# A change to a kernel

A Trainium2 kernel in Tile for eight cores. Each change is traced through the code before it is run; then its result is given, and at the end why.

## The inputs

From the reference program:

~~~python
kernel_name = 'mk_decoder_postln_d1_seqx_r4_ec7d72'
~~~

The reference program's inputs, by name, type and shape, before any split over the cores:

~~~text
x: bfloat16 [16, 256, 512]
ctx_2048: bfloat16 [16, 256, 512]
L0_attn_Wq: bfloat16 [512, 512]
L0_attn_bq: bfloat16 [512]
L0_attn_Bq: bfloat16 [16, 512]
L0_attn_Aq: bfloat16 [512, 16]
L0_attn_Wk: bfloat16 [512, 512]
L0_attn_bk: bfloat16 [512]
L0_attn_Bk: bfloat16 [16, 512]
L0_attn_Ak: bfloat16 [512, 16]
L0_attn_Wv: bfloat16 [512, 512]
L0_attn_bv: bfloat16 [512]
L0_attn_Bv: bfloat16 [16, 512]
L0_attn_Av: bfloat16 [512, 16]
L0_attn_Wo: bfloat16 [512, 512]
L0_attn_bo: bfloat16 [512]
L0_attn_Bo: bfloat16 [16, 512]
L0_attn_Ao: bfloat16 [512, 16]
L0_xattn_Wq: bfloat16 [256, 256]
L0_xattn_bq: bfloat16 [256]
L0_xattn_Wk: bfloat16 [256, 256]
L0_xattn_bk: bfloat16 [256]
L0_xattn_Wv: bfloat16 [256, 256]
L0_xattn_bv: bfloat16 [256]
L0_xattn_Wo: bfloat16 [256, 256]
L0_xattn_bo: bfloat16 [256]
L0_ffn_w_gating: bfloat16 [2, 512, 2048]
L0_ffn_w_linear: bfloat16 [2048, 512]
~~~

## The kernel

This version passes the check below.

~~~python
from collections import deque
import numpy as np
from concourse import mybir
AF = mybir.ActivationFunctionType
OP = mybir.AluOpType
AX = mybir.AxisListType
F32 = mybir.dt.float32
BF = mybir.dt.bfloat16
FH = mybir.dt.float16
I16 = mybir.dt.int16
CORES = ("core_a", "core_b", "hbm")
def input_shard_spec():
    return {
        "x": (CORES, None, None),
        "ctx_2048": (CORES, None, None),
        "L0_ffn_w_gating": (None, None, CORES),
        "L0_ffn_w_linear": (CORES, None),
    }
def _consts():
    c = np.zeros((128, 135), np.float32)
    c[:, 0:128] = np.eye(128)
    for p in range(128):
        if p % 32 == 0:
            c[p, 128] = 1.0
        c[p, 129 + (1 if p % 32 >= 16 else 0)] = 1.0
        if p < 64:
            c[p, 131 + p // 16] = 0.5
    return c
def kernel(tc, ins, outs):
    nc = tc.nc
    out = outs[0]
    P = 128
    SA_SCALE = 32.0 ** -0.5
    XA_SCALE = 0.25
    RNE_BF = 1.5 * 2.0 ** 27
    RNE_FH = 1.5 * 2.0 ** 30
    RNE_SUB = 1.5 * 2.0 ** 14
    SUB = 2.0 ** -6
    table = nc.inline_tensor(_consts(), name="ktable")
    with tc.sbuf_pool(name="per", bufs=1) as per, \
         tc.sbuf_pool(name="wk", bufs=2) as wk, \
         tc.psum_pool(name="pss", bufs=2) as pss, \
         tc.psum_pool(name="psm", bufs=4) as psm:
        wpool = tc.sbuf_pool(name="mid", bufs=1)
        wt = wpool.__enter__()
        def mtile(shape=(128, 512), dt=F32):
            return psm.tile(list(shape), dt, tag="m", name="m")
        xn = wk.tile([P, 4, 512], BF, tag="r2", name="xn")
        nc.sync.dma_start(out=xn[:], in_=ins["x"][:, :, :].flatten_outer_dims().rearrange("(c p) d -> p c d", p=P))
        tab = per.tile([P, 135], F32, name="tab")
        nc.scalar.dma_start(out=tab[:], in_=table[:])
        wn = {}
        an = wt.tile([P, 4, 64], BF, name="an")
        bmat = wt.tile([P, 512], BF, name="bmat")
        brow = wt.tile([8, P], BF, name="brow")
        brow2 = wt.tile([12, P], BF, name="brow2")
        amat = {n: wt.tile([P, 512], BF, name="am" + n) for n in "qkvo"}
        nc.vector.memset(bmat[64:128, :], 0.0)
        for n in "qkvo":
            nc.vector.memset(amat[n][64:128, :], 0.0)
        wqk = wk.tile([P, 2, 4, 512], BF, tag="big", name="wqk", bufs=4)
        wvo = wk.tile([P, 2, 4, 512], BF, tag="big", name="wvo", bufs=4)
        for i, n in enumerate("qkvo"):
            wn[n] = (wqk if i < 2 else wvo)[:, i % 2, :, :]
        def load_w(eng, n):
            eng.dma_start(out=wn[n], in_=ins["L0_attn_W" + n][:, :].rearrange("(c p) d -> p c d", p=P))
        def load_ab(eng, n):
            i = "qkvo".index(n)
            eng.dma_start(out=an[:, :, 16 * i:16 * i + 16], in_=ins["L0_attn_A" + n][:, :].rearrange("(p f) r -> p f r", p=P))
            eng.dma_start(out=bmat[16 * i:16 * i + 16, :], in_=ins["L0_attn_B" + n][:, :])
        def load_b(eng, tile, nm, r0, k):
            eng.dma_start(out=tile[r0:r0 + k, :], in_=ins[nm][:].rearrange("(c p) -> c p", p=P))
        load_w(nc.sync, "q")
        load_ab(nc.scalar, "q")
        load_w(nc.sync, "k")
        load_ab(nc.scalar, "k")
        load_ab(nc.gpsimd, "v")
        load_ab(nc.gpsimd, "o")
        load_b(nc.scalar, brow, "L0_attn_bq", 0, 4)
        load_b(nc.scalar, brow, "L0_attn_bk", 4, 4)
        load_w(nc.sync, "v")
        ctx = per.tile([P, 4, 512], BF, name="ctx")
        nc.sync.dma_start(out=ctx[:], in_=ins["ctx_2048"][:, :, :].flatten_outer_dims().rearrange("(c p) d -> p c d", p=P))
        xw = {}
        for i, n in enumerate("kvqo"):
            xw[n] = wt.tile([P, 2, 256], BF, name="xw" + n)
            nc.gpsimd.dma_start(out=xw[n][:], in_=ins["L0_xattn_W" + n][:, :].rearrange("(c p) d -> p c d", p=P))
        load_w(nc.sync, "o")
        for (nm, r0, k) in (("L0_xattn_bq", 0, 2), ("L0_xattn_bk", 2, 2), ("L0_xattn_bo", 4, 2), ("L0_xattn_bv", 6, 2), ("L0_attn_bv", 8, 4)):
            load_b(nc.sync, brow2, nm, r0, k)
        bob = per.tile([P, 512], BF, name="bob")
        nc.sync.dma_start(out=bob[:], in_=ins["L0_attn_bo"][:].partition_broadcast(P))
        fw = wk.tile([P, 3072], BF, tag="big", name="fw", bufs=4)
        for g in range(2):
            nc.sync.dma_start(
                out=fw[:, g * 1024:(g + 1) * 1024].rearrange("p (c h) -> p c h", c=4),
                in_=ins["L0_ffn_w_gating"][g, :, :].rearrange("(c p) h -> p c h", p=P))
        nc.sync.dma_start(out=fw[:, 2048:3072].rearrange("p (c f) -> p c f", c=2),
                          in_=ins["L0_ffn_w_linear"][:, :].rearrange("(c p) f -> p c f", p=P))
        idb = per.tile([P, P], BF, name="idb")
        nc.vector.tensor_copy(idb[:], tab[:, 0:128])
        idh = per.tile([P, P], FH, name="idh")
        nc.gpsimd.tensor_copy(idh[:], tab[:, 0:128])
        sel = per.tile([P, P], BF, name="sel")
        nc.gpsimd.tensor_copy(sel[:], tab[:, 128:129].to_broadcast([P, P]))
        mhalf = per.tile([P, 2], F32, name="mhalf")
        nc.gpsimd.memset(mhalf[:], -0.5)
        nmx = [per.tile([P, 2, 4, 32], BF, name=f"nmx{i}") for i in range(3)]
        for t in nmx:
            nc.gpsimd.memset(t[:], 0.0)
        xv = [per.tile([P, 4, 16, 17], FH, name=f"xv{b}") for b in range(2)]
        va = [wt.tile([P, 2, 16, 33], FH, name=f"sav{b}") for b in range(2)]
        for b in range(2):
            nc.gpsimd.memset(va[b][:, :, :, 32:33], 1.0)
            nc.gpsimd.memset(xv[b][:, :, :, 16:17], 1.0)
        wall = per.tile([P, 8, 3072], BF, name="wall")
        def quant_weights():
            for i in range(3):
                w = fw[:, i * 1024:(i + 1) * 1024]
                fa = wt.tile([P, 1024], BF, tag="sapT", name="fa", bufs=3)
                fb = wt.tile([P, 1024], BF, tag="sapT", name="fb", bufs=3)
                nc.vector.tensor_scalar(fa[:].bitcast(I16), w.bitcast(I16), RNE_BF, RNE_BF, OP.add, OP.subtract)
                nc.vector.tensor_scalar(w, w, -SUB, SUB, OP.max, OP.min)
                nc.vector.tensor_scalar(w, w, RNE_SUB, RNE_SUB, OP.add, OP.subtract)
                nc.vector.tensor_scalar(fb[:], fa[:], -SUB, SUB, OP.max, OP.min)
                nc.vector.tensor_tensor(fa[:], fa[:], fb[:], OP.subtract)
                nc.vector.tensor_tensor(w, w, fa[:], OP.add)
        xT = wt.tile([P, 4, 512], BF, name="xT")
        def x_transpose(b):
            for half in range(2):
                pt = mtile([P, 2, 2, P], BF)
                for d2 in range(2):
                    for c in range(2):
                        dc = half * 2 + d2
                        nc.tensor.transpose(pt[:, d2, c, :], xn[:, b * 2 + c, dc * P:(dc + 1) * P], idb[:])
                nc.vector.tensor_copy(xT[:, half * 2:half * 2 + 2, b * 256:(b + 1) * 256], pt[:].rearrange("p a c t -> p a (c t)"))
        weT = {}
        bcol = per.tile([P, 8], F32, name="bcol")
        bcol2 = per.tile([P, 12], F32, name="bcol2")
        def lora_prep():
            pa = mtile([64, 4, P], BF)
            for f in range(4):
                nc.tensor.transpose(pa[:, f, :], an[:, f, :], idb[:])
            for i, n in enumerate("qkvo"):
                nc.vector.tensor_scalar(amat[n][0:64, :].rearrange("r (p f) -> r f p", f=4), pa[:],
                                        tab[0:64, 131 + i:132 + i], None, OP.mult)
        def weff_dc(n, dc, eng):
            if n not in weT:
                weT[n] = wt.tile([P, 4, 512], FH, name="we" + n)
            pw = mtile()
            for oc in range(4):
                nc.tensor.matmul(pw[:, oc * P:(oc + 1) * P], lhsT=wn[n][:, oc, dc * P:(dc + 1) * P], rhs=idb[:],
                                 start=(oc == 0), stop=False, skip_group_check=True)
            nc.tensor.matmul(pw[:], lhsT=bmat[:, dc * P:(dc + 1) * P], rhs=amat[n][:], start=False, stop=True, skip_group_check=True)
            if eng == "v":
                nc.vector.tensor_copy(weT[n][:, dc, :], pw[:])
            else:
                nc.scalar.copy(weT[n][:, dc, :], pw[:])
        xwT = {}
        def xweff(n, eng):
            xwT[n] = per.tile([P, 2, 256], BF, name="xwT" + n)
            pt = mtile([P, 2, 2, P], BF)
            for cc in range(2):
                for oc in range(2):
                    nc.tensor.transpose(pt[:, cc, oc, :], xw[n][:, oc, cc * P:(cc + 1) * P], idb[:])
            src, dst = pt[:].rearrange("p a b c -> p a (b c)"), xwT[n][:]
            if eng == "v":
                nc.vector.tensor_copy(dst, src)
            else:
                nc.scalar.copy(dst, src)
        def ln_stats(r2):
            st = wk.tile([P, 2, 6], F32, tag="st", name="st")
            mv = wk.tile([P, 2, 2], F32, tag="mv", name="mv")
            for c in range(2):
                nc.vector.bn_stats(st[:, c, :], r2[:, c, :])
                nc.vector.bn_aggr(mv[:, c, :], st[:, c, :])
            rs = wk.tile([P, 2], F32, tag="rs", name="rs")
            ve = wk.tile([P, 2], F32, tag="ve", name="ve")
            nc.gpsimd.tensor_scalar(ve[:], mv[:, :, 1], 1e-5, 1.0, OP.add, OP.mult)
            nc.gpsimd.tensor_tensor(rs[:], ve[:], mhalf[:], OP.pow)
            return mv, rs
        x1h = [per.tile([P, 2, 512], FH, name=f"x1h_{b}") for b in range(2)]
        x2h = [per.tile([P, 2, 512], FH, name=f"x2h_{b}") for b in range(2)]
        xb = wt.tile([P, 4, 512], FH, name="xb")
        qT = [wt.tile([P, 4, 256], FH, name=f"saq{b}") for b in range(2)]
        kT = [wt.tile([P, 4, 256], FH, name=f"sak{b}") for b in range(2)]
        def sa_qk(b, i, mt2, eng):
            n, t = "qk"[i], (qT, kT)[i][b]
            tok = slice(b * 256, (b + 1) * 256)
            pq = mtile([P, 2, 256])
            for m in range(2):
                mt = mt2 * 2 + m
                for dc in range(4):
                    nc.tensor.matmul(pq[:, m, :], lhsT=weT[n][:, dc, mt * P:(mt + 1) * P], rhs=xT[:, dc, tok],
                                     start=(dc == 0), stop=(dc == 3), skip_group_check=True)
            if eng == "v":
                nc.vector.tensor_tensor(t[:, mt2 * 2:mt2 * 2 + 2, :], pq[:],
                                        bcol[:, i * 4 + mt2 * 2:i * 4 + mt2 * 2 + 2].unsqueeze(2).to_broadcast([P, 2, 256]), OP.add)
            else:
                for m in range(2):
                    mt = mt2 * 2 + m
                    nc.scalar.activation(t[:, mt, :], pq[:, m, :], AF.Identity, bias=bcol[:, i * 4 + mt:i * 4 + mt + 1])
        def sa_v(b, kc):
            pv = mtile()
            for dc in range(4):
                nc.tensor.matmul(pv[:], lhsT=xT[:, dc, b * 256 + kc * P:b * 256 + (kc + 1) * P], rhs=weT["v"][:, dc, :],
                                 start=(dc == 0), stop=(dc == 3))
            nc.scalar.copy(va[b][:, kc, :, 0:32], pv[:].rearrange("p (h e) -> p h e", e=32))
        def sa_max(i):
            k, j0 = i // 4, i % 4
            b, g = k // 4, k % 4
            ps = [mtile([P, 2, 256]) for _ in range(2)]
            for qc in range(2):
                for jj in range(2):
                    r = slice(32 * (j0 + jj), 32 * (j0 + jj) + 32)
                    nc.tensor.matmul(ps[jj][:, qc, :], lhsT=qT[b][r, g, qc * P:(qc + 1) * P], rhs=kT[b][r, g, :],
                                     start=True, stop=True, skip_group_check=True)
            for jj in range(2):
                nc.vector.tensor_reduce(nmx[k % 3][:, :, j0 + jj, 0], ps[jj][:], axis=AX.X, op=OP.max, negate=True)
        nmT = {}
        def sa_maxT(k):
            pn = mtile([P, 2, P], BF)
            for qc in range(2):
                nc.tensor.transpose(pn[:, qc, :], nmx[k % 3][:, qc, :, :].rearrange("p j g -> p (j g)"), idb[:])
            nmT[k] = wt.tile([P, 256], BF, tag="nmT", name="nmT", bufs=2)
            nc.vector.tensor_copy(nmT[k][:], pn[:].rearrange("p a b -> p (a b)"))
        pTs = {}
        def sa_exp(k, jp):
            b, g = k // 4, k % 4
            ps = pss.tile([P, 2, 2, 256], F32, tag="s", name="s2")
            for kc in range(2):
                for jj in range(2):
                    r = slice(32 * (jp * 2 + jj), 32 * (jp * 2 + jj) + 32)
                    nc.tensor.matmul(ps[:, jj, kc, :], lhsT=kT[b][r, g, kc * P:(kc + 1) * P], rhs=qT[b][r, g, :],
                                     start=True, stop=False, skip_group_check=True)
                for jj in range(2):
                    r = slice(32 * (jp * 2 + jj), 32 * (jp * 2 + jj) + 32)
                    nc.tensor.matmul(ps[:, jj, kc, :], lhsT=sel[r, :], rhs=nmT[k][r, :],
                                     start=False, stop=True, skip_group_check=True)
            pTs[k, jp] = wt.tile([P, 2, 2, 256], BF, tag="sapT", name="sapT", bufs=3)
            nc.scalar.activation(pTs[k, jp][:], ps[:], AF.Exp, scale=SA_SCALE)
        sapo = {}
        at = [wt.tile([P, 2, 512], FH, name=f"at{b}") for b in range(2)]
        def sa_pv(k, jp):
            b, g = k // 4, k % 4
            if jp == 0:
                sapo[k] = mtile([P, 2, 4, 33])
            po, pT = sapo[k], pTs.pop((k, jp))
            for jj in range(2):
                j = jp * 2 + jj
                for qc in range(2):
                    for kc in range(2):
                        nc.tensor.matmul(po[:, qc, j, :], lhsT=pT[:, jj, kc, qc * P:(qc + 1) * P], rhs=va[b][:, kc, g * 4 + j, :],
                                         start=(kc == 0), stop=(kc == 1), skip_group_check=True)
            if jp == 1:
                rec = wk.tile([P, 2, 4, 1], F32, tag="rec", name="rec")
                nc.vector.reciprocal(rec[:], po[:, :, :, 32:33])
                nc.vector.tensor_tensor(at[b][:, :, g * P:(g + 1) * P].rearrange("p q (j e) -> p q j e", e=32), po[:, :, :, 0:32],
                                        rec[:].to_broadcast([P, 2, 4, 32]), OP.mult)
        def sa_tail(b):
            aT = wt.tile([P, 4, 256], FH, tag="aT", name="aT", bufs=2)
            for half in range(2):
                pt = mtile([P, 2, 2, P], FH)
                for d2 in range(2):
                    for qc in range(2):
                        dc = half * 2 + d2
                        nc.tensor.transpose(pt[:, d2, qc, :], at[b][:, qc, dc * P:(dc + 1) * P], idh[:])
                nc.scalar.copy(aT[:, half * 2:half * 2 + 2, :], pt[:].rearrange("p a c t -> p a (c t)"))
                yield
            r2 = wk.tile([P, 2, 512], F32, tag="r2", name="r2")
            for qc in range(2):
                py = mtile()
                for dc in range(4):
                    nc.tensor.matmul(py[:], lhsT=aT[:, dc, qc * P:(qc + 1) * P], rhs=weT["o"][:, dc, :], start=(dc == 0), stop=(dc == 3))
                nc.vector.tensor_tensor(r2[:, qc, :], py[:], xb[:, b * 2 + qc, :], OP.add)
                yield
            mv, rs = ln_stats(r2)
            for qc in range(2):
                nc.vector.tensor_scalar(x1h[b][:, qc, :], r2[:, qc, :], mv[:, qc, 0:1], rs[:, qc:qc + 1], OP.subtract, OP.mult)
        xk = [per.tile([P, 2, 512], FH, name=f"xk{b}") for b in range(2)]
        def xattn_k(b, mt):
            pk = mtile()
            for cc_ in range(2):
                nc.tensor.matmul(pk[:], lhsT=xwT["k"][:, cc_, mt * P:(mt + 1) * P], rhs=ctx[:, b * 2 + cc_, :], start=(cc_ == 0), stop=(cc_ == 1))
            nc.scalar.activation(xk[b][:, mt, :], pk[:], AF.Identity, bias=bcol2[:, 2 + mt:3 + mt])
        def xattn_v(b, s2):
            pv = mtile([P, 2, 256])
            for s in range(2):
                sc = s2 * 2 + s
                for cc_ in range(2):
                    nc.tensor.matmul(pv[:, s, :], lhsT=ctx[:, b * 2 + cc_, sc * P:(sc + 1) * P], rhs=xwT["v"][:, cc_, :],
                                     start=(cc_ == 0), stop=(cc_ == 1), skip_group_check=True)
            nc.scalar.copy(xv[b][:, s2 * 2:s2 * 2 + 2, :, 0:16], pv[:].rearrange("p s (h e) -> p s h e", e=16))
        qmb = per.tile([P, 2, 2], F32, name="qmb")
        bo2 = per.tile([P, 2], F32, name="bo2")
        xq, oT, xpT, xpo = {}, {}, {}, {}
        def xattn_q(b):
            xq[b] = wk.tile([P, 2, 2, 512], FH, tag="xq", name="xq")
            oT[b] = wk.tile([P, 4, 256], FH, tag="oT", name="oT", bufs=2)
            for mt in range(2):
                pq = mtile()
                for cc_ in range(2):
                    nc.tensor.matmul(pq[:], lhsT=xwT["q"][:, cc_, mt * P:(mt + 1) * P], rhs=x1h[b][:, cc_, :], start=(cc_ == 0), stop=(cc_ == 1))
                for ab in range(2):
                    nc.vector.tensor_scalar(xq[b][:, mt, ab, :], pq[:], tab[:, 129 + ab:130 + ab], qmb[:, mt, ab:ab + 1], OP.mult, OP.add)
                yield
        def xa_scores(s):
            i, sc = s // 4, s % 4
            b, mt, ab, jp = i // 8, i // 4 % 2, i // 2 % 2, i % 2
            if sc == 0:
                xpT[i] = wk.tile([P, 4, 2, 512], BF, tag="big", name="xpT", bufs=4)
            ps = pss.tile([P, 2, 512], F32, tag="s", name="s3")
            for jj in range(2):
                j = jp * 2 + jj
                r = slice(32 * j, 32 * j + 32)
                nc.tensor.matmul(ps[:, jj, :], lhsT=xk[b][r, mt, sc * P:(sc + 1) * P], rhs=xq[b][r, mt, ab, :], start=True, stop=True)
            nc.scalar.activation(xpT[i][:, sc, :, :], ps[:], AF.Exp, scale=XA_SCALE)
        def xa_pv(s):
            i, t = s // 4, s % 4
            b, mt, ab, jp = i // 8, i // 4 % 2, i // 2 % 2, i % 2
            if jp == 0 and t == 0:
                xpo[i // 2] = mtile([P, 4, 4, 17])
            po = xpo[i // 2]
            for jj in range(2):
                j = jp * 2 + jj
                head = mt * 8 + j * 2 + ab
                for sc in range(4):
                    nc.tensor.matmul(po[:, t, j, :], lhsT=xpT[i][:, sc, jj, t * P:(t + 1) * P], rhs=xv[b][:, sc, head, :],
                                     start=(sc == 0), stop=(sc == 3), skip_group_check=True)
            if jp == 1 and t == 3:
                rec = wk.tile([P, 4, 4, 1], F32, tag="recx", name="recx")
                nc.vector.reciprocal(rec[:], po[:, :, :, 16:17])
                nc.vector.tensor_tensor(
                    oT[b][:, :, mt * P:(mt + 1) * P].rearrange("p t (j a e) -> p t j a e", a=2, e=16)[:, :, :, ab, :],
                    po[:, :, :, 0:16], rec[:].to_broadcast([P, 4, 4, 16]), OP.mult)
        x2qT = {}
        def xa_tail(b):
            oc_ = wk.tile([P, 2, 512], FH, tag="oc", name="oc", bufs=1)
            for cc_ in range(2):
                pt = mtile([P, 4, P], FH)
                for t in range(4):
                    nc.tensor.transpose(pt[:, t, :], oT[b][:, t, cc_ * P:(cc_ + 1) * P], idh[:])
                nc.vector.tensor_copy(oc_[:, cc_, :], pt[:].rearrange("p a b -> p (a b)"))
                yield
            r2 = wk.tile([P, 2, 512], F32, tag="r2", name="r2")
            for mt in range(2):
                py = mtile()
                for cc_ in range(2):
                    nc.tensor.matmul(py[:], lhsT=xwT["o"][:, cc_, mt * P:(mt + 1) * P], rhs=oc_[:, cc_, :], start=(cc_ == 0), stop=(cc_ == 1))
                nc.vector.scalar_tensor_tensor(r2[:, mt, :], py[:], bo2[:, mt:mt + 1], x1h[b][:, mt, :], OP.add, OP.add)
                yield
            mv, rs = ln_stats(r2)
            for c in range(2):
                nc.vector.tensor_scalar(x2h[b][:, c, :], r2[:, c, :], mv[:, c, 0:1], rs[:, c:c + 1], OP.subtract, OP.mult)
            x2q = wk.tile([P, 2, 512], FH, tag="x2q", name="x2q")
            nc.vector.tensor_scalar(x2q[:].bitcast(I16), x2h[b][:].bitcast(I16), RNE_FH, RNE_FH, OP.add, OP.subtract)
            x2qT[b] = x2q
        def x2_transpose(b, late):
            xT2 = late.tile([P, 4, 256], FH, tag="xT2", name="xT2", bufs=2)
            for half in range(2):
                pt = mtile([P, 2, 2, P], FH)
                for d2 in range(2):
                    for c in range(2):
                        dc = half * 2 + d2
                        nc.tensor.transpose(pt[:, d2, c, :], x2qT[b][:, c, dc * P:(dc + 1) * P], idh[:])
                nc.vector.tensor_copy(xT2[:, half * 2:half * 2 + 2, :], pt[:].rearrange("p a c t -> p a (c t)"))
                yield
            x2qT[b] = xT2
        res = per.tile([P, 2, 2, 512], BF, name="res")
        actq = {}
        def ffn_mm(b, r, g):
            pg = mtile([P, 2, 256])
            for c in range(2):
                for f in range(4):
                    off = g * 1024 + f * 256 + c * P
                    nc.tensor.matmul(pg[:, c, :], lhsT=wall[:, r, off:off + P], rhs=x2qT[b][:, f, :],
                                     start=(f == 0), stop=(f == 3), skip_group_check=True)
                    if f % 4 == 3:
                        yield None
            yield pg
        def ffn0_up(late):
            gr = late.tile([P, 16, 256], BF, name="gr")
            f1 = late.tile([P, 16, 256], BF, name="f1")
            for r in range(8):
                for g, dst in ((0, gr), (1, f1)):
                    for pg in ffn_mm(0, r, g):
                        if pg is None:
                            yield
                    nc.vector.tensor_copy(dst[:, r * 2:r * 2 + 2, :], pg[:])
            actq["gr"], actq["f1"] = gr, f1
        def ffn0_act(late):
            gr, f1 = actq["gr"], actq["f1"]
            act = late.tile([P, 16, 256], BF, tag="act", name="act", bufs=2)
            actq[0] = act
            for r in range(4):
                s = slice(r * 4, r * 4 + 4)
                nc.scalar.activation(gr[:, s, :], gr[:, s, :], AF.Gelu_apprx_tanh)
                nc.vector.tensor_tensor(f1[:, s, :], gr[:, s, :], f1[:, s, :], OP.mult)
                nc.vector.tensor_scalar(act[:, s, :].bitcast(I16), f1[:, s, :].bitcast(I16), RNE_BF, RNE_BF, OP.add, OP.subtract)
        def ffn_up(b, late):
            act = late.tile([P, 16, 256], BF, tag="act", name="act", bufs=2)
            actq[b] = act
            for r in range(8):
                for pg0 in ffn_mm(b, r, 0):
                    if pg0 is None:
                        yield
                ge = late.tile([P, 2, 256], BF, tag="ge", name="ge", bufs=2)
                nc.scalar.activation(ge[:], pg0[:], AF.Gelu_apprx_tanh)
                for pg1 in ffn_mm(b, r, 1):
                    if pg1 is None:
                        yield
                ar = late.tile([P, 2, 256], BF, tag="ar", name="ar", bufs=2)
                nc.vector.tensor_tensor(ar[:], pg1[:], ge[:], OP.mult)
                nc.vector.tensor_scalar(act[:, r * 2:r * 2 + 2, :].bitcast(I16), ar[:].bitcast(I16), RNE_BF, RNE_BF, OP.add, OP.subtract)
        def ffn_down(b, c):
            py = mtile()
            for hc in range(16):
                r, k = hc // 2, hc % 2
                nc.tensor.matmul(py[:], lhsT=actq[b][:, hc, c * P:(c + 1) * P], rhs=wall[:, r, 2048 + k * 512:2048 + (k + 1) * 512],
                                 start=(hc == 0), stop=(hc == 15))
                if hc % 2 == 1:
                    yield
            r2 = wk.tile([P, 512], F32, tag="r3", name="r3")
            nc.vector.tensor_tensor(r2[:], py[:], x2h[b][:, c, :], OP.add)
            st = wk.tile([P, 6], F32, tag="st3", name="st3")
            mv = wk.tile([P, 2], F32, tag="mv3", name="mv3")
            nc.vector.bn_stats(st[:], r2[:])
            nc.vector.bn_aggr(mv[:], st[:])
            rs = wk.tile([P, 1], F32, tag="rs3", name="rs3")
            nc.gpsimd.tensor_scalar(rs[:], mv[:, 1:2], 1e-5, 1.0, OP.add, OP.mult)
            nc.gpsimd.tensor_tensor(rs[:], rs[:], mhalf[:, 0:1], OP.pow)
            nc.vector.tensor_scalar(res[:, b, c, :], r2[:], mv[:, 0:1], rs[:], OP.subtract, OP.mult)
        def emit(b, c):
            every = wk.tile([P, 8, 512], BF, tag="big", name="every", bufs=4)
            with tc.collective(replica_groups=[list(range(8))], shared_outs=[every[:]], sems=1) as cc:
                (recv,) = cc.sems
                inc = cc.remote_dma_broadcast_einops(every[:], res[:, b, c, :], remote_sem=recv, repeat="R p f -> S p R f")
                cc.wait_inc(recv, inc, acquire=[every[:]])
            for h in range(2):
                eng = (nc.sync, nc.scalar)[h]
                eng.dma_start(out=out[:, c * P:(c + 1) * P, :].rearrange("(r b) p f -> b p r f", b=2)[b, :, h * 4:h * 4 + 4, :],
                              in_=every[:, h * 4:h * 4 + 4, :])
        fillers = deque()
        def fill(n=1):
            while n > 0 and fillers:
                try:
                    next(fillers[0])
                    n -= 1
                except StopIteration:
                    fillers.popleft()
        def each(*calls):
            for f, *a in calls:
                f(*a)
                yield
        def flush():
            while fillers:
                fill(1)
        x_transpose(0)
        lora_prep()
        for dc in range(4):
            weff_dc("q", dc, "va"[dc % 2])
        x_transpose(1)
        for dc in range(4):
            weff_dc("k", dc, "av"[dc % 2])
        pb = mtile([P, 8], BF)
        nc.tensor.transpose(pb[:], brow[:], idb[0:8, 0:8])
        nc.vector.tensor_copy(bcol[:], pb[:])
        for mt2 in range(2):
            sa_qk(0, 0, mt2, "av"[mt2])
            sa_qk(0, 1, mt2, "av"[mt2])
        def small_cols():
            pb2 = mtile([P, 12], BF)
            nc.tensor.transpose(pb2[:], brow2[:], idb[0:12, 0:12])
            nc.vector.tensor_copy(bcol2[:], pb2[:])
            for ab in range(2):
                nc.vector.tensor_scalar(qmb[:, :, ab], bcol2[:, 0:2], tab[:, 129 + ab:130 + ab], None, OP.mult)
            nc.gpsimd.tensor_copy(bvc[:], bcol2[:, 8:12].unsqueeze(2).to_broadcast([P, 4, P]))
            nc.gpsimd.tensor_copy(bvx[:], bcol2[:, 6:8])
        bvc = wt.tile([P, 4, P], FH, name="bvc")
        bvx = wt.tile([P, 2], BF, name="bvx")
        def fold_bv():
            pv = mtile()
            for dc in range(4):
                nc.tensor.matmul(pv[:], lhsT=bvc[:, dc, :], rhs=weT["o"][:, dc, :], start=(dc == 0), stop=(dc == 3))
            bos = wt.tile([P, 512], FH, name="bos")
            nc.vector.tensor_tensor(bos[:], pv[:], bob[:], OP.add)
            for c in range(4):
                nc.gpsimd.tensor_tensor(xb[:, c, :], xn[:, c, :], bos[:], OP.add)
        def fold_xbv():
            pv = mtile([P, 2])
            for mt in range(2):
                for cc_ in range(2):
                    nc.tensor.matmul(pv[:, mt:mt + 1], lhsT=xwT["o"][:, cc_, mt * P:(mt + 1) * P], rhs=bvx[:, cc_:cc_ + 1],
                                     start=(cc_ == 0), stop=(cc_ == 1), skip_group_check=True)
            nc.vector.tensor_tensor(bo2[:], pv[:], bcol2[:, 4:6], OP.add)
        if True:
            fillers.append(each(*[(weff_dc, "v", dc, "a") for dc in range(4)], (small_cols,), (sa_v, 0, 0), (sa_v, 0, 1)))
            fillers.append(each((sa_qk, 1, 0, 0, "a"), (sa_qk, 1, 1, 0, "a"), (xweff, "k", "a"), (xweff, "v", "a"), (sa_qk, 1, 0, 1, "a"), (sa_qk, 1, 1, 1, "a"),
                                (sa_v, 1, 0), (sa_v, 1, 1),
                                *[(weff_dc, "o", dc, "a") for dc in range(4)], (xweff, "q", "a"), (xweff, "o", "a"),
                                (fold_bv,), *[(xattn_k, 0, m) for m in range(2)], (fold_xbv,), *[(xattn_v, 0, m) for m in range(2)]))
            sa_max(0)
            fill(1)
            sa_max(2)
            fill(1)
            sa_max(4)
            fill(2)
            sa_maxT(0)
            fill(3)
            for k in range(8):
                sa_exp(k, 0)
                if k > 0:
                    sa_pv(k - 1, 1)
                if 4 * k + 6 < 32:
                    sa_max(4 * k + 6)
                fill(2)
                if k == 4:
                    fillers.append(sa_tail(0))
                    fillers.append(xattn_q(0))
                sa_exp(k, 1)
                sa_pv(k, 0)
                if 4 * k + 8 < 32:
                    sa_max(4 * k + 8)
                fill(2)
                if k < 7:
                    sa_maxT(k + 1)
            sa_pv(7, 1)
            flush()
            fillers.append(sa_tail(1))
            fillers.append(each(*[(xattn_k, 1, m) for m in range(2)], *[(xattn_v, 1, m) for m in range(2)]))
            fillers.append(xattn_q(1))
        with tc.manual_schedule(engines={mybir.EngineType.PE}):
            for s in range(32):
                xa_scores(s)
                if s >= 4:
                    xa_pv(s - 4)
                if s % 4 == 3:
                    fill(1)
            flush()
            quant_weights()
            with tc.collective(replica_groups=[list(range(8))], shared_outs=[wall[:]], sems=1) as cc:
                (recv,) = cc.sems
                inc = cc.remote_dma_broadcast_einops(wall[:], fw[:], remote_sem=recv, repeat="R p f -> S p R f")
                cc.wait_inc(recv, inc, acquire=[wall[:]])
            wpool.__exit__(None, None, None)
            with tc.sbuf_pool(name="late", bufs=1, reuse_waits="tile") as late:
                for s in range(32, 64):
                    xa_scores(s)
                    xa_pv(s - 4)
                    if s == 36:
                        fillers.append(xa_tail(0))
                        fillers.append(x2_transpose(0, late))
                        fillers.append(ffn0_up(late))
                    if s >= 38:
                        fill(1)
                for s in range(60, 64):
                    xa_pv(s)
                flush()
                ffn0_act(late)
                tail = xa_tail(1)
                fillers.append(ffn_down(0, 0))
                fillers.append(ffn_down(0, 1))
                for _ in tail:
                    fill(2)
                fill(6)
                for _ in x2_transpose(1, late):
                    fill(1)
                flush()
                emit(0, 0)
                emit(0, 1)
                fillers.append(ffn_up(1, late))
                flush()
                for c in range(2):
                    for _ in ffn_down(1, c):
                        pass
                    emit(1, c)
~~~

## The check

Each version is built for the chip and then run in the instruction-level simulator with its race detector on. The run must end, and the outputs must be finite and agree with the reference within bounds. A version can fail by a data race, a semaphore race, a deadlock, NaN or inf, wrong values, a read of memory that it has not written, or a refusal by the build. The simulator fills memory that was never written with NaN and refuses most reads of bytes that still belong to an earlier tile. Tile gives a tile its slot at its first write; tiles of one tag take their slots in the order in which the code first writes them, while other ready work may be reordered; a deadlock over slots is found when the kernel is built.

## Change 1, to the kernel above

~~~diff
--- before.py
+++ after.py
@@ -15,16 +15,17 @@
         "ctx_2048": (CORES, None, None),
         "L0_ffn_w_gating": (None, None, CORES),
         "L0_ffn_w_linear": (CORES, None),
+        **{f"L0_attn_W{n}": (("core_a", "core_b"), "hbm") for n in "qkvo"},
+        **{f"L0_attn_A{n}": (("core_a", "core_b"), None) for n in "qkvo"},
+        **{f"L0_attn_B{n}": (None, "hbm") for n in "qkvo"},
     }
 def _consts():
-    c = np.zeros((128, 135), np.float32)
+    c = np.zeros((128, 131), np.float32)
     c[:, 0:128] = np.eye(128)
     for p in range(128):
         if p % 32 == 0:
             c[p, 128] = 1.0
         c[p, 129 + (1 if p % 32 >= 16 else 0)] = 1.0
-        if p < 64:
-            c[p, 131 + p // 16] = 0.5
     return c
 def kernel(tc, ins, outs):
     nc = tc.nc
@@ -45,58 +46,58 @@
         wt = wpool.__enter__()
         def mtile(shape=(128, 512), dt=F32):
             return psm.tile(list(shape), dt, tag="m", name="m")
-        xn = wk.tile([P, 4, 512], BF, tag="r2", name="xn")
-        nc.sync.dma_start(out=xn[:], in_=ins["x"][:, :, :].flatten_outer_dims().rearrange("(c p) d -> p c d", p=P))
-        tab = per.tile([P, 135], F32, name="tab")
-        nc.scalar.dma_start(out=tab[:], in_=table[:])
-        wn = {}
-        an = wt.tile([P, 4, 64], BF, name="an")
-        bmat = wt.tile([P, 512], BF, name="bmat")
+        wnat = wt.tile([P, 4, 256], BF, name="wnat")
+        anat = wt.tile([P, P], BF, name="anat")
+        bnat = wt.tile([P, 256], BF, name="bnat")
+        nc.vector.memset(anat[:], 0.0)
+        nc.vector.memset(bnat[:], 0.0)
+        xw = wt.tile([P, 4, 2, 256], BF, name="xw")
         brow = wt.tile([8, P], BF, name="brow")
         brow2 = wt.tile([12, P], BF, name="brow2")
-        amat = {n: wt.tile([P, 512], BF, name="am" + n) for n in "qkvo"}
-        nc.vector.memset(bmat[64:128, :], 0.0)
-        for n in "qkvo":
-            nc.vector.memset(amat[n][64:128, :], 0.0)
-        wqk = wk.tile([P, 2, 4, 512], BF, tag="big", name="wqk", bufs=4)
-        wvo = wk.tile([P, 2, 4, 512], BF, tag="big", name="wvo", bufs=4)
-        for i, n in enumerate("qkvo"):
-            wn[n] = (wqk if i < 2 else wvo)[:, i % 2, :, :]
+        tab = per.tile([P, 131], F32, name="tab")
+        xn = wk.tile([P, 4, 512], BF, tag="r2", name="xn")
+        ctx = per.tile([P, 4, 512], BF, name="ctx")
+        bob = per.tile([P, 512], BF, name="bob")
+        fw = wk.tile([P, 3072], BF, tag="big", name="fw", bufs=4)
         def load_w(eng, n):
-            eng.dma_start(out=wn[n], in_=ins["L0_attn_W" + n][:, :].rearrange("(c p) d -> p c d", p=P))
-        def load_ab(eng, n):
-            i = "qkvo".index(n)
-            eng.dma_start(out=an[:, :, 16 * i:16 * i + 16], in_=ins["L0_attn_A" + n][:, :].rearrange("(p f) r -> p f r", p=P))
-            eng.dma_start(out=bmat[16 * i:16 * i + 16, :], in_=ins["L0_attn_B" + n][:, :])
+            eng.dma_start(out=wnat[:, "qkvo".index(n), :], in_=ins["L0_attn_W" + n][:, :])
+        def load_a(eng, n):
+            i = 32 * "qkvo".index(n)
+            eng.dma_start(out=anat[:, i:i + 16], in_=ins["L0_attn_A" + n][:, :])
+        def load_bm(eng, n):
+            i = 32 * "qkvo".index(n)
+            eng.dma_start(out=bnat[i:i + 16, :], in_=ins["L0_attn_B" + n][:, :])
+        def load_x(eng, b):
+            eng.dma_start(out=xn[:, 2 * b:2 * b + 2, :], in_=ins["x"][b, :, :].rearrange("(c p) d -> p c d", p=P))
         def load_b(eng, tile, nm, r0, k):
             eng.dma_start(out=tile[r0:r0 + k, :], in_=ins[nm][:].rearrange("(c p) -> c p", p=P))
+        nc.scalar.dma_start(out=tab[:], in_=table[:])
         load_w(nc.sync, "q")
-        load_ab(nc.scalar, "q")
-        load_w(nc.sync, "k")
-        load_ab(nc.scalar, "k")
-        load_ab(nc.gpsimd, "v")
-        load_ab(nc.gpsimd, "o")
-        load_b(nc.scalar, brow, "L0_attn_bq", 0, 4)
-        load_b(nc.scalar, brow, "L0_attn_bk", 4, 4)
-        load_w(nc.sync, "v")
-        ctx = per.tile([P, 4, 512], BF, name="ctx")
-        nc.sync.dma_start(out=ctx[:], in_=ins["ctx_2048"][:, :, :].flatten_outer_dims().rearrange("(c p) d -> p c d", p=P))
-        xw = {}
-        for i, n in enumerate("kvqo"):
-            xw[n] = wt.tile([P, 2, 256], BF, name="xw" + n)
-            nc.gpsimd.dma_start(out=xw[n][:], in_=ins["L0_xattn_W" + n][:, :].rearrange("(c p) d -> p c d", p=P))
-        load_w(nc.sync, "o")
-        for (nm, r0, k) in (("L0_xattn_bq", 0, 2), ("L0_xattn_bk", 2, 2), ("L0_xattn_bo", 4, 2), ("L0_xattn_bv", 6, 2), ("L0_attn_bv", 8, 4)):
-            load_b(nc.sync, brow2, nm, r0, k)
-        bob = per.tile([P, 512], BF, name="bob")
-        nc.sync.dma_start(out=bob[:], in_=ins["L0_attn_bo"][:].partition_broadcast(P))
-        fw = wk.tile([P, 3072], BF, tag="big", name="fw", bufs=4)
+        load_a(nc.scalar, "q")
+        load_a(nc.sync, "k")
+        load_w(nc.scalar, "k")
+        load_bm(nc.sync, "q")
+        load_bm(nc.scalar, "k")
+        for n in "vo":
+            load_w(nc.gpsimd, n)
+            load_a(nc.gpsimd, n)
+            load_bm(nc.gpsimd, n)
+        load_x(nc.sync, 0)
+        load_x(nc.scalar, 1)
+        for i, n in enumerate("qkvo"):
+            (nc.sync, nc.scalar)[i % 2].dma_start(out=xw[:, i, :, :], in_=ins["L0_xattn_W" + n][:, :].rearrange("(c p) d -> p c d", p=P))
         for g in range(2):
-            nc.sync.dma_start(
+            (nc.sync, nc.scalar)[g].dma_start(
                 out=fw[:, g * 1024:(g + 1) * 1024].rearrange("p (c h) -> p c h", c=4),
                 in_=ins["L0_ffn_w_gating"][g, :, :].rearrange("(c p) h -> p c h", p=P))
         nc.sync.dma_start(out=fw[:, 2048:3072].rearrange("p (c f) -> p c f", c=2),
                           in_=ins["L0_ffn_w_linear"][:, :].rearrange("(c p) f -> p c f", p=P))
+        load_b(nc.sync, brow, "L0_attn_bq", 0, 4)
+        load_b(nc.sync, brow, "L0_attn_bk", 4, 4)
+        for (nm, r0, k) in (("L0_xattn_bq", 0, 2), ("L0_xattn_bk", 2, 2), ("L0_xattn_bo", 4, 2), ("L0_xattn_bv", 6, 2), ("L0_attn_bv", 8, 4)):
+            load_b(nc.sync, brow2, nm, r0, k)
+        nc.sync.dma_start(out=bob[:], in_=ins["L0_attn_bo"][:].partition_broadcast(P))
+        nc.sync.dma_start(out=ctx[:], in_=ins["ctx_2048"][:, :, :].flatten_outer_dims().rearrange("(c p) d -> p c d", p=P))
         idb = per.tile([P, P], BF, name="idb")
         nc.vector.tensor_copy(idb[:], tab[:, 0:128])
         idh = per.tile([P, P], FH, name="idh")
@@ -134,40 +135,49 @@
                         dc = half * 2 + d2
                         nc.tensor.transpose(pt[:, d2, c, :], xn[:, b * 2 + c, dc * P:(dc + 1) * P], idb[:])
                 nc.vector.tensor_copy(xT[:, half * 2:half * 2 + 2, b * 256:(b + 1) * 256], pt[:].rearrange("p a c t -> p a (c t)"))
-        weT = {}
         bcol = per.tile([P, 8], F32, name="bcol")
         bcol2 = per.tile([P, 12], F32, name="bcol2")
+        mine = [wt.tile([P, 2, 2, P], FH, name=f"mine{i}") for i in range(2)]
+        allw = [wt.tile([P, 8, 2, 2, P], FH, name=f"allw{i}") for i in range(2)]
+        def weT(n, dc, mt=None):
+            i, m = divmod("qkvo".index(n), 2)
+            return allw[i][:, dc // 2::2, m, dc % 2, :] if mt is None else allw[i][:, 2 * mt + dc // 2, m, dc % 2, :]
+        am = wt.tile([P, P], BF, name="am")
         def lora_prep():
-            pa = mtile([64, 4, P], BF)
-            for f in range(4):
-                nc.tensor.transpose(pa[:, f, :], an[:, f, :], idb[:])
-            for i, n in enumerate("qkvo"):
-                nc.vector.tensor_scalar(amat[n][0:64, :].rearrange("r (p f) -> r f p", f=4), pa[:],
-                                        tab[0:64, 131 + i:132 + i], None, OP.mult)
-        def weff_dc(n, dc, eng):
-            if n not in weT:
-                weT[n] = wt.tile([P, 4, 512], FH, name="we" + n)
-            pw = mtile()
-            for oc in range(4):
-                nc.tensor.matmul(pw[:, oc * P:(oc + 1) * P], lhsT=wn[n][:, oc, dc * P:(dc + 1) * P], rhs=idb[:],
-                                 start=(oc == 0), stop=False, skip_group_check=True)
-            nc.tensor.matmul(pw[:], lhsT=bmat[:, dc * P:(dc + 1) * P], rhs=amat[n][:], start=False, stop=True, skip_group_check=True)
-            if eng == "v":
-                nc.vector.tensor_copy(weT[n][:, dc, :], pw[:])
-            else:
-                nc.scalar.copy(weT[n][:, dc, :], pw[:])
-        xwT = {}
+            pa = mtile([P, P], BF)
+            nc.tensor.transpose(pa[:], anat[:], idb[:])
+            nc.vector.tensor_scalar(am[:], pa[:], 0.5, None, OP.mult)
+        def weff(i):
+            pw = mtile([P, 2, 2, P])
+            for m in range(2):
+                for dl in range(2):
+                    nc.tensor.matmul(pw[:, m, dl, :], lhsT=wnat[:, 2 * i + m, dl * P:(dl + 1) * P], rhs=idb[:],
+                                     start=(m + dl == 0), stop=False, skip_group_check=True)
+            for m in range(2):
+                r = slice(32 * (2 * i + m), 32 * (2 * i + m) + 32)
+                for dl in range(2):
+                    nc.tensor.matmul(pw[:, m, dl, :], lhsT=bnat[r, dl * P:(dl + 1) * P], rhs=am[r, :],
+                                     start=False, stop=(m + dl == 2), skip_group_check=True)
+            nc.vector.tensor_copy(mine[i][:], pw[:])
+        xwt = {}
+        def xwT(n, cc, mt=None):
+            return xwt[n][:, cc, :] if mt is None else xwt[n][:, cc, mt * P:(mt + 1) * P]
         def xweff(n, eng):
-            xwT[n] = per.tile([P, 2, 256], BF, name="xwT" + n)
+            xwt[n] = per.tile([P, 2, 256], BF, name="xwT" + n)
             pt = mtile([P, 2, 2, P], BF)
             for cc in range(2):
                 for oc in range(2):
-                    nc.tensor.transpose(pt[:, cc, oc, :], xw[n][:, oc, cc * P:(cc + 1) * P], idb[:])
-            src, dst = pt[:].rearrange("p a b c -> p a (b c)"), xwT[n][:]
+                    nc.tensor.transpose(pt[:, cc, oc, :], xw[:, "qkvo".index(n), oc, cc * P:(cc + 1) * P], idb[:])
+            src, dst = pt[:].rearrange("p a b c -> p a (b c)"), xwt[n][:]
             if eng == "v":
                 nc.vector.tensor_copy(dst, src)
             else:
                 nc.scalar.copy(dst, src)
+        def gather(dst, src):
+            with tc.collective(replica_groups=[list(range(8))], shared_outs=[dst], sems=1) as cc:
+                (recv,) = cc.sems
+                inc = cc.remote_dma_broadcast_einops(dst, src, remote_sem=recv, repeat="R p f -> S p R f")
+                cc.wait_inc(recv, inc, acquire=[dst])
         def ln_stats(r2):
             st = wk.tile([P, 2, 6], F32, tag="st", name="st")
             mv = wk.tile([P, 2, 2], F32, tag="mv", name="mv")
@@ -191,7 +201,7 @@
             for m in range(2):
                 mt = mt2 * 2 + m
                 for dc in range(4):
-                    nc.tensor.matmul(pq[:, m, :], lhsT=weT[n][:, dc, mt * P:(mt + 1) * P], rhs=xT[:, dc, tok],
+                    nc.tensor.matmul(pq[:, m, :], lhsT=weT(n, dc, mt), rhs=xT[:, dc, tok],
                                      start=(dc == 0), stop=(dc == 3), skip_group_check=True)
             if eng == "v":
                 nc.vector.tensor_tensor(t[:, mt2 * 2:mt2 * 2 + 2, :], pq[:],
@@ -203,7 +213,7 @@
         def sa_v(b, kc):
             pv = mtile()
             for dc in range(4):
-                nc.tensor.matmul(pv[:], lhsT=xT[:, dc, b * 256 + kc * P:b * 256 + (kc + 1) * P], rhs=weT["v"][:, dc, :],
+                nc.tensor.matmul(pv[:].rearrange("p (r o) -> p r o", r=4), lhsT=xT[:, dc, b * 256 + kc * P:b * 256 + (kc + 1) * P], rhs=weT("v", dc),
                                  start=(dc == 0), stop=(dc == 3))
             nc.scalar.copy(va[b][:, kc, :, 0:32], pv[:].rearrange("p (h e) -> p h e", e=32))
         def sa_max(i):
@@ -271,7 +281,7 @@
             for qc in range(2):
                 py = mtile()
                 for dc in range(4):
-                    nc.tensor.matmul(py[:], lhsT=aT[:, dc, qc * P:(qc + 1) * P], rhs=weT["o"][:, dc, :], start=(dc == 0), stop=(dc == 3))
+                    nc.tensor.matmul(py[:].rearrange("p (r o) -> p r o", r=4), lhsT=aT[:, dc, qc * P:(qc + 1) * P], rhs=weT("o", dc), start=(dc == 0), stop=(dc == 3))
                 nc.vector.tensor_tensor(r2[:, qc, :], py[:], xb[:, b * 2 + qc, :], OP.add)
                 yield
             mv, rs = ln_stats(r2)
@@ -281,14 +291,14 @@
         def xattn_k(b, mt):
             pk = mtile()
             for cc_ in range(2):
-                nc.tensor.matmul(pk[:], lhsT=xwT["k"][:, cc_, mt * P:(mt + 1) * P], rhs=ctx[:, b * 2 + cc_, :], start=(cc_ == 0), stop=(cc_ == 1))
+                nc.tensor.matmul(pk[:], lhsT=xwT("k", cc_, mt), rhs=ctx[:, b * 2 + cc_, :], start=(cc_ == 0), stop=(cc_ == 1))
             nc.scalar.activation(xk[b][:, mt, :], pk[:], AF.Identity, bias=bcol2[:, 2 + mt:3 + mt])
         def xattn_v(b, s2):
             pv = mtile([P, 2, 256])
             for s in range(2):
                 sc = s2 * 2 + s
                 for cc_ in range(2):
-                    nc.tensor.matmul(pv[:, s, :], lhsT=ctx[:, b * 2 + cc_, sc * P:(sc + 1) * P], rhs=xwT["v"][:, cc_, :],
+                    nc.tensor.matmul(pv[:, s, :], lhsT=ctx[:, b * 2 + cc_, sc * P:(sc + 1) * P], rhs=xwT("v", cc_),
                                      start=(cc_ == 0), stop=(cc_ == 1), skip_group_check=True)
             nc.scalar.copy(xv[b][:, s2 * 2:s2 * 2 + 2, :, 0:16], pv[:].rearrange("p s (h e) -> p s h e", e=16))
         qmb = per.tile([P, 2, 2], F32, name="qmb")
@@ -300,7 +310,7 @@
             for mt in range(2):
                 pq = mtile()
                 for cc_ in range(2):
-                    nc.tensor.matmul(pq[:], lhsT=xwT["q"][:, cc_, mt * P:(mt + 1) * P], rhs=x1h[b][:, cc_, :], start=(cc_ == 0), stop=(cc_ == 1))
+                    nc.tensor.matmul(pq[:], lhsT=xwT("q", cc_, mt), rhs=x1h[b][:, cc_, :], start=(cc_ == 0), stop=(cc_ == 1))
                 for ab in range(2):
                     nc.vector.tensor_scalar(xq[b][:, mt, ab, :], pq[:], tab[:, 129 + ab:130 + ab], qmb[:, mt, ab:ab + 1], OP.mult, OP.add)
                 yield
@@ -346,7 +356,7 @@
             for mt in range(2):
                 py = mtile()
                 for cc_ in range(2):
-                    nc.tensor.matmul(py[:], lhsT=xwT["o"][:, cc_, mt * P:(mt + 1) * P], rhs=oc_[:, cc_, :], start=(cc_ == 0), stop=(cc_ == 1))
+                    nc.tensor.matmul(py[:], lhsT=xwT("o", cc_, mt), rhs=oc_[:, cc_, :], start=(cc_ == 0), stop=(cc_ == 1))
                 nc.vector.scalar_tensor_tensor(r2[:, mt, :], py[:], bo2[:, mt:mt + 1], x1h[b][:, mt, :], OP.add, OP.add)
                 yield
             mv, rs = ln_stats(r2)
@@ -455,16 +465,20 @@
         def flush():
             while fillers:
                 fill(1)
+        lora_prep()
+        weff(0)
+        gather(allw[0][:].rearrange("p r n d o -> p r (n d o)"), mine[0][:].rearrange("p n d o -> p (n d o)"))
+        weff(1)
+        gather(allw[1][:].rearrange("p r n d o -> p r (n d o)"), mine[1][:].rearrange("p n d o -> p (n d o)"))
         x_transpose(0)
-        lora_prep()
-        for dc in range(4):
-            weff_dc("q", dc, "va"[dc % 2])
         x_transpose(1)
-        for dc in range(4):
-            weff_dc("k", dc, "av"[dc % 2])
+        for n in "kvqo":
+            xweff(n, "v")
         pb = mtile([P, 8], BF)
         nc.tensor.transpose(pb[:], brow[:], idb[0:8, 0:8])
         nc.vector.tensor_copy(bcol[:], pb[:])
+        quant_weights()
+        gather(wall[:], fw[:])
         for mt2 in range(2):
             sa_qk(0, 0, mt2, "av"[mt2])
             sa_qk(0, 1, mt2, "av"[mt2])
@@ -481,7 +495,7 @@
         def fold_bv():
             pv = mtile()
             for dc in range(4):
-                nc.tensor.matmul(pv[:], lhsT=bvc[:, dc, :], rhs=weT["o"][:, dc, :], start=(dc == 0), stop=(dc == 3))
+                nc.tensor.matmul(pv[:].rearrange("p (r o) -> p r o", r=4), lhsT=bvc[:, dc, :], rhs=weT("o", dc), start=(dc == 0), stop=(dc == 3))
             bos = wt.tile([P, 512], FH, name="bos")
             nc.vector.tensor_tensor(bos[:], pv[:], bob[:], OP.add)
             for c in range(4):
@@ -490,15 +504,13 @@
             pv = mtile([P, 2])
             for mt in range(2):
                 for cc_ in range(2):
-                    nc.tensor.matmul(pv[:, mt:mt + 1], lhsT=xwT["o"][:, cc_, mt * P:(mt + 1) * P], rhs=bvx[:, cc_:cc_ + 1],
+                    nc.tensor.matmul(pv[:, mt:mt + 1], lhsT=xwT("o", cc_, mt), rhs=bvx[:, cc_:cc_ + 1],
                                      start=(cc_ == 0), stop=(cc_ == 1), skip_group_check=True)
             nc.vector.tensor_tensor(bo2[:], pv[:], bcol2[:, 4:6], OP.add)
         if True:
-            fillers.append(each(*[(weff_dc, "v", dc, "a") for dc in range(4)], (small_cols,), (sa_v, 0, 0), (sa_v, 0, 1)))
-            fillers.append(each((sa_qk, 1, 0, 0, "a"), (sa_qk, 1, 1, 0, "a"), (xweff, "k", "a"), (xweff, "v", "a"), (sa_qk, 1, 0, 1, "a"), (sa_qk, 1, 1, 1, "a"),
-                                (sa_v, 1, 0), (sa_v, 1, 1),
-                                *[(weff_dc, "o", dc, "a") for dc in range(4)], (xweff, "q", "a"), (xweff, "o", "a"),
-                                (fold_bv,), *[(xattn_k, 0, m) for m in range(2)], (fold_xbv,), *[(xattn_v, 0, m) for m in range(2)]))
+            fillers.append(each((small_cols,), (sa_v, 0, 0), (sa_v, 0, 1)))
+            fillers.append(each((sa_qk, 1, 0, 0, "a"), (sa_qk, 1, 1, 0, "a"), (sa_qk, 1, 0, 1, "a"), (sa_qk, 1, 1, 1, "a"),
+                                (sa_v, 1, 0), (sa_v, 1, 1), (fold_bv,), *[(xattn_k, 0, m) for m in range(2)], (fold_xbv,), *[(xattn_v, 0, m) for m in range(2)]))
             sa_max(0)
             fill(1)
             sa_max(2)
@@ -506,14 +518,14 @@
             sa_max(4)
             fill(2)
             sa_maxT(0)
-            fill(3)
+            fill(1)
             for k in range(8):
                 sa_exp(k, 0)
                 if k > 0:
                     sa_pv(k - 1, 1)
                 if 4 * k + 6 < 32:
                     sa_max(4 * k + 6)
-                fill(2)
+                fill(1)
                 if k == 4:
                     fillers.append(sa_tail(0))
                     fillers.append(xattn_q(0))
@@ -521,7 +533,7 @@
                 sa_pv(k, 0)
                 if 4 * k + 8 < 32:
                     sa_max(4 * k + 8)
-                fill(2)
+                fill(1)
                 if k < 7:
                     sa_maxT(k + 1)
             sa_pv(7, 1)
@@ -537,11 +549,6 @@
                 if s % 4 == 3:
                     fill(1)
             flush()
-            quant_weights()
-            with tc.collective(replica_groups=[list(range(8))], shared_outs=[wall[:]], sems=1) as cc:
-                (recv,) = cc.sems
-                inc = cc.remote_dma_broadcast_einops(wall[:], fw[:], remote_sem=recv, repeat="R p f -> S p R f")
-                cc.wait_inc(recv, inc, acquire=[wall[:]])
             wpool.__exit__(None, None, None)
             with tc.sbuf_pool(name="late", bufs=1, reuse_waits="tile") as late:
                 for s in range(32, 64):
~~~

### Trace

**1. The diff in order.**
- `input_shard_spec`: W splits rows over 4 (core_a, core_b) and columns over 2 (hbm); A splits rows over 4; B splits columns over 2.
- `_consts`: the table shrinks to 131 columns and the 0.5 masks go.
- Loads: new `wnat`, `anat`, `bnat`, a single `xw`; `wqk`/`wvo` leave tag "big"; queues are redistributed.
- `lora_prep`, `weff`, `mine`, `allw`, `am`: one PSUM tag "m" tile for each `weff(i)`.
- `xwT`, `weT` become functions; `gather` is a helper holding one semaphore.
- `sa_qk`, `sa_v`, `sa_tail`, `xattn_*`, `fold_*` take the new operands.
- Prologue: two weight gathers, `xweff` four times, then `quant_weights` and the gather of `wall`, moved from the middle.
- Filler lists and `fill` counts shrink; the old `wall` collective is removed.

**2. Shard shapes and table.** W is 512×512, so a core gets 128 out-rows × 256 in-columns, matching `wnat[:, n, :]` of [128,256]. A gives [128,16], matching `anat[:, i:i + 16]`; B gives [16,256], matching `bnat[i:i + 16, :]`. The remaining uses of `tab` read columns 0:128, 128:129 and 129+ab up to 130, all inside 131.

**3. Are all bytes written before use?** `anat` and `bnat` are cleared by `nc.vector.memset` before the DMAs land, and Tile orders the overlap. The transpose of `anat` puts A row r of projection n at partition 32n+r; partitions 32n+16 to 32n+31 come from cleared columns and are zero. `bnat` has the same gaps. `am` is the whole `pa` times 0.5, equal to the old mask on the used rows. No NaN enters here.

**4. The index of the gathered weights.** Rank r counts core_a, core_b, hbm, so r = 2·mt + hbm, with mt the out-row block and hbm the in-column half. The output view `(r b) p f` in `emit` uses the same flat rank order for the x shards. For dc=0, mt=0: `allw[i][:, 0, m, 0, :]`. For dc=3, mt=2: rank 2·2+1=5, dl=1, which is columns 256+128, that is in-block 3. The slice `dc // 2::2` for dc=3 takes ranks 1,3,5,7, four blocks of 128, matching the output view `r=4`. The flattening `n d o` is the same in `mine` and `allw`. The values are right.

**5. `weff(0)` by hand.** `pw = mtile([P, 2, 2, P])` is 4·128 fp32 = 2048 bytes a partition, exactly one bank. First loop, K=128: (0,0) has start=True and clears the bank's bits; (0,1), (1,0), (1,1) find clear bits and overwrite their own columns. Accumulation flags: the second loop has start=False, so each adds to its own columns; stop is set at m+dl==2, only (1,1). The arithmetic is sound.

**6. Which PE rows does the second loop use?** `r = slice(32 * (2 * i + m), 32 * (2 * i + m) + 32)` gives:
- i=0: m=0 → rows 0–31; m=1 → rows 32–63.
- i=1: m=0 → rows 64–95; m=1 → rows 96–127.

The operands `bnat[r, ...]` and `am[r, :]` start at those partitions, with K=32, so these are row tiles: tile (0,0) for m=0 and (32,0) for m=1. The output of all four is `pw`, all 128 partitions, one bank.

Question: does anything order (m=0, dl=1) before (m=1, dl=0)? The issue sequence is row 0 dl0, row 0 dl1, row 32 dl0, row 32 dl1, with no instruction of another engine between them. Both are TensorE writes, so Tile supplies only queue order. The Trainium skill's tensor engine page states that matmuls in distinct row groups run concurrently, starting about 4 ns apart; its PSUM page states that different row tiles may not access one PSUM bank at the same time, and that two such writes into one bank and quadrant raise the collision. Disjoint columns do not help, as the rule is by bank and quadrant. Each write here has 128 fp32 columns, so the overlap is long.

**7. Is the same shape elsewhere kept apart?** In `sa_max`, `ps = [mtile(...) for _ in range(2)]` gives each row tile `jj` its own bank. In `sa_exp`, `ps[:, jj, kc, :]` has 2·256 fp32 = 2 KiB per `jj`, so each row tile has a bank. In `xa_scores`, `ps[:, jj, :]` is 512 fp32, again a bank per `jj`. The removed `weff_dc` used `bmat[:, ...]` with all 128 rows. So `weff` alone mixes row tiles in one bank, in both calls. The conflict stands.

**8. Gathers and slots.** Each `gather` has its own semaphore and waits on its own `inc` with `acquire=[dst]`. `allw` and `mine` are fresh single tiles of the mid pool, freed only after their readers. `fw` is now the first tile of tag "big" and is released after its early gather; the `xpT` tiles follow, four slots. `quant_weights` uses six tiles over three "sapT" slots; `fb` and `fa` of each trip end at the adds of that trip, so the slots turn over. No cycle appears.

**9. Legality and space.** `quant_weights` is unchanged code on VectorE. A three-dimensional rhs [128,4,128] streams 512 columns to one bank. Mid-pool space: four FH `weT` of 4 KiB, four `amat` of 1 KiB, `bmat` and `an` go; `allw` 2·8 KiB, `mine` 2 KiB, `wnat` 2 KiB and small tiles come, so it does not grow.

**10. Filler order.** `fill(1)`: small_cols; `fill(1)`: sa_v(0,0); `fill(2)`: sa_v(0,1), sa_qk(1,0,0); `fill(1)`: sa_qk(1,1,0). At k=0: the two remaining sa_qk; k=1: sa_v(1,·); k=2: fold_bv, xattn_k; k=3: xattn_k, fold_xbv; k=4: xattn_v twice. `va[0]` is written before `sa_pv(0, 0)`, `kT[1]` before `sa_max(18)` at k=3, and `xb` before `sa_tail(0)` at k=5. `flush` empties the rest. This closes.

**11. Weighing.** Values, slots, gathers and initialisation hold. The one fault is in `weff`: row tiles 0 and 32 (then 64 and 96) write one bank back to back with nothing but queue order. It comes with the first `weff(0)`, before any gather, on every schedule that keeps the code's order. The forecast is a PSUM bank conflict reported as a race; the remaining doubt is whether the two matmuls are counted as overlapping.

Verdict before the run: it fails with a data race (chance of passing: 10 in 100).

### Result

The version failed with a data race.

~~~text
concourse.bass_interp.WorkerRaceCondition: Worker process crashed during simulation: 1 (exit code 1), 2 (exit code 1), 3 (exit code 1), 4 (exit code 1), 5 (exit code 1), 6 (exit code 1), 7 (exit code 1), 8 (exit code 1)
Worker 1 raised bass_rust.PsumBankConflict: PSUM bank conflict (core 0): PE WRITE(m_203) and the earlier PE WRITE(m_203) both use PSUM bank 7, partitions 0-31, and nothing orders them: the earlier instruction is PE instruction #14 and engine PE is only synchronized with PE instructions through #2. PSUM collision: two Tensor Engine matmuls from different row tiles (stationary operands at SBUF partitions 0 and 32, tiling mode 32x128) write the same PSUM bank quadrant (partitions 0-127 and 0-127) without ordering. The PE array runs different row tiles of one tiling mode concurrently; on trn2 this [cut]
Prior Instruction I-209 :  PE Matmult out=[dt.float32@m_203_set+128:[[512, 128], [1, 128]]] in=[dt.bfloat16@am_183_set:[[128, 32], [1, 128]], dt.bfloat16@bnat_111_set+128:[[256, 32], [1, 128]]] start_tensor_calc=False stop_tensor_calc=False tile_size=(32, 128) tile_position=(0, 0) ldweights=False  layer=timed_kernel
Current Instruction I-210 :  PE Matmult out=[dt.float32@m_203_set+256:[[512, 128], [1, 128]]] in=[dt.bfloat16@am_183_set+4096:[[128, 32], [1, 128]], dt.bfloat16@bnat_111_set+8192:[[256, 32], [1, 128]]] start_tensor_calc=False stop_tensor_calc=False tile_size=(32, 128) tile_position=(32, 0) ldweights=False  layer=timed_kernel
Prior Instruction Traceback:
File "kernel.py", line 469, in kernel
weff(0)
File "kernel.py", line 159, in weff
nc.tensor.matmul(pw[:, m, dl, :], lhsT=bnat[r, dl * P:(dl + 1) * P], rhs=am[r, :],
~~~

## Trying a fix

Step 6 found this fault. The message's I-209 is m=0, dl=1 of `weff(0)` at tile position (0, 0); I-210 is m=1, dl=0 at (32, 0). Both write m_203 in bank 7, unordered. Each row tile needs its own bank, also in `weff(1)`.

~~~diff
--- before.py
+++ after.py
@@ -149,15 +149,16 @@
             nc.vector.tensor_scalar(am[:], pa[:], 0.5, None, OP.mult)
         def weff(i):
-            pw = mtile([P, 2, 2, P])
+            pw = [mtile([P, 2, P]) for _ in range(2)]
             for m in range(2):
                 for dl in range(2):
-                    nc.tensor.matmul(pw[:, m, dl, :], lhsT=wnat[:, 2 * i + m, dl * P:(dl + 1) * P], rhs=idb[:],
-                                     start=(m + dl == 0), stop=False, skip_group_check=True)
+                    nc.tensor.matmul(pw[m][:, dl, :], lhsT=wnat[:, 2 * i + m, dl * P:(dl + 1) * P], rhs=idb[:],
+                                     start=(dl == 0), stop=False, skip_group_check=True)
             for m in range(2):
                 r = slice(32 * (2 * i + m), 32 * (2 * i + m) + 32)
                 for dl in range(2):
-                    nc.tensor.matmul(pw[:, m, dl, :], lhsT=bnat[r, dl * P:(dl + 1) * P], rhs=am[r, :],
-                                     start=False, stop=(m + dl == 2), skip_group_check=True)
-            nc.vector.tensor_copy(mine[i][:], pw[:])
+                    nc.tensor.matmul(pw[m][:, dl, :], lhsT=bnat[r, dl * P:(dl + 1) * P], rhs=am[r, :],
+                                     start=False, stop=(dl == 1), skip_group_check=True)
+            for m in range(2):
+                nc.vector.tensor_copy(mine[i][:, m, :, :], pw[m][:])
         xwt = {}
         def xwT(n, cc, mt=None):
~~~

Each `m` now has its own PSUM tile, so row tiles 0 and 32, then 64 and 96, never share a bank. Each bank is cleared once, at dl=0. Two tiles at a time fit the four slots of tag "m", and the copies release them. SBUF use does not change. The remaining risk is a later fault that the first one hid, in the early gathers or the reordered prologue; the trace found none there. Chance of passing: 82 in 100.

The patched version passed the check.

The run confirms that separate banks for the two row tiles end the conflict, and that the gathers and fillers behind it pass in the simulator; the patched version was not run on a chip. It cures the fault, and the 32-row contraction of the change stays. It gives up the single tile and copy of each `weff` call: two "m" slots and two copies take their place.

## Why change 1 failed

The Trainium skill's PSUM page decides: two row tiles of one tiling mode may not write one bank and quadrant at the same time, in disjoint columns either. Before the change `weff_dc` contracted all 128 rows, so no row tiles arose. A chip would be harmed: that page reports error 1004 for such writes from four fp32 columns up, and these have 128.

The trace in hindsight. The forecast was right, and by the right cause. Step 6 decided it, and step 7 showed that the other row-tiled loops keep one bank per tile, the form that the patched version takes over.

Step 8 is false in "`fb` and `fa` of each trip end at the adds": `fb` is last read by the `OP.subtract`, and only `fa` by the closing add. The slots still turn over. The same step says that each `gather` "waits on its own `inc`"; `cc.wait_inc` only declares the count, and later accesses of `dst` on this core wait for it. Step 3 says "A row r" where the transpose puts column r of A at partition 32n+r; the layout it concludes is right.

What step 10 says of `sa_max(18)` at k=3 is true but does not settle the order alone: the first reader of `kT[1]` is `sa_max(16)` at k=2. The writes of `kT[1]` come by k=0, so the closure holds.

The result settles step 11's doubt: the two matmuls do count as overlapping.

To carry over. When matmuls contract slices of the rows at different start partitions, so that they are different row tiles of one tiling mode, check that no two of them can write one PSUM bank and quadrant at the same time, even in disjoint columns; TensorE queue order alone does not separate them.
